# A change to a kernel

A Trainium2 kernel in raw Bass. Each change is traced through the code before it is run; then its result is given, and at the end why.

## The inputs

From the reference program:

~~~python
kernel_name = 'mk_seq_preln_d2_jaxref_r4_95ff60'
~~~

The reference program's inputs, by name, type and shape:

~~~text
L0_attn_x: float32 [4, 1024, 256]
L0_attn_Wq: float32 [512, 256]
L0_attn_Wkv_down: float32 [64, 256]
L0_attn_Wk_up: float32 [512, 64]
L0_attn_Wv_up: float32 [512, 64]
L0_attn_Wo: float32 [256, 512]
L0_ffn_w1_w: float32 [1024, 256]
L0_ffn_w1_s: float32 [1024]
L0_ffn_w2_w: float32 [1024, 256]
L0_ffn_w2_s: float32 [1024]
L0_ffn_h1_w: float32 [1024, 1024]
L0_ffn_h1_s: float32 [1024]
L0_ffn_h2_w: float32 [1024, 1024]
L0_ffn_h2_s: float32 [1024]
L0_ffn_w3_w: float32 [256, 1024]
L0_ffn_w3_s: float32 [256]
L1_attn_wq: float32 [256, 256]
L1_attn_wk: float32 [256, 256]
L1_attn_wv: float32 [256, 256]
L1_attn_wo: float32 [256, 256]
L1_ffn_w_gate: int32 [768, 256]
L1_ffn_w_up: int32 [768, 256]
L1_ffn_w_down: int32 [256, 768]
~~~

## The kernel

This version passes the check below. Parts that the changes do not touch are left out, as marked.

~~~python
from contextlib import ExitStack
import numpy as np
import concourse.bass as bass
from concourse import mybir
F32 = mybir.dt.float32
F32R = mybir.dt.float32r
I32 = mybir.dt.int32
ALU = mybir.AluOpType
ACT = mybir.ActivationFunctionType
AX = mybir.AxisListType
B, T, D = 4, 1024, 256
NT = T // 128
# ... lines 13 to 21 left out
    def sem(self, name):
        self.sems.append(self.nc.alloc_semaphore(f"s_{self.tag}_{name}"))
        return self.sems[-1]
# ... lines 25 to 39 left out
        self.eng, self.passed = eng, {}
    def wait_ge(self, sem, value):
        if self.passed.get(sem, 0) < value:
            self.passed[sem] = value
            self.eng.wait_ge(sem, value)
    def wait_free(self, ring, key):
        for sem, value in ring.freed(key):
            self.wait_ge(sem, value)
class Ring:
    def __init__(self, place, name, n, order, double=(), slots=None, before=None):
# ... lines 50 to 53 left out
        self.before = {}
        for at, key in enumerate(order):
            first, width = (slots[at] if slots else place_at % n), 2 if key[0] in double else 1
            taken = [(first + i) % n for i in range(width)]
# ... lines 58 to 64 left out
            uses[first] += 1
            self.at[key], self.full_at[key] = first, uses[first]
# ... lines 67 to 79 left out
def f32(ap):
    return ap.bitcast(F32)
def mm(pe, out, lhsT, rhs, start=True, stop=True):
    return pe.eng.matmul(out, lhsT, rhs, start=start, stop=stop, skip_group_check=True)
def products(pe, out, terms):
    for i, (w, x) in enumerate(terms):
# ... lines 86 to 89 left out
class Norm:
# ... lines 91 to 108 left out
    def load(self, sp, i, src):
        for half in range(self.halves if i else 0):
            for f in range(2):
                sp.wait_ge(*self.home(i - 1)[1].filled(("turn", i - 1, f, half)))
        for j in range(self.halves):
            sp.eng.dma_start(self.x[:, 4 * j:4 * j + 4, :], src[:, 4 * j:4 * j + 4, :]).then_inc(self.s_x[j], 16)
# ... lines 115 to 167 left out
    def turn_dve(self, dve, i, f, half):
        key = ("turn", i, f, half)
        cols = slice(512 * half, 512 * half + 512)
        dve.wait_ge(self.s_hi, self.turns(i, f, half))
        banks, ring = self.home(i)
        dve.eng.tensor_tensor(self.lo[:, f, cols], banks[ring.slot(key)][:, :], f32(self.hi[:, f, cols]),
                              ALU.subtract).then_inc(ring.free(key))
def attention_a(nc, x_in, x_out, weights, scales, c_ident, scratch, wtiles, wcopy, dtiles, dcopy, shared):
    NH, NG, NP, AHEAD = 2, 4, 6, 6
    SCALE = 64 ** -0.5
    UB = 2 * NG
    NU = B * UB
    STEPS = NU * NT
    PAIRS = STEPS // 2
    TAIL = [(B - 1, t) for t in range(NT // 2, NT)]
# ... lines 183 to 187 left out
    def norm_at(u, j):
        b, n = u // UB, 4 * (u % UB) + j
        at = (13, 14, 17, 18, 19, 20, 21)
        return (b + 1, at.index(n)) if n in at and (b + 1 < B or at.index(n) in (0, 1, 4, 5)) else None
    def turn_at(u, j):
        b, n = u // UB, 4 * (u % UB) + j - 22
        return (b + 1, n) if 0 <= n < (2 if b + 1 < B else 1) else None
    def latent_at(u, j):
        return u // UB + 1 if u // UB + 1 < B and (u % UB, j) == (6, 0) else None
    def values_at(u, j):
        return u // UB + 1 if u // UB + 1 < B and (u % UB, j) == (6, 2) else None
# ... lines 199 to 216 left out
    def out_at(u, j):
        if j == 3 and u >= NU - 2:
            return B - 1, 2 * (u - NU + 2) + 1
        if j == 1 and u >= NU - 2:
            return B - 1, 2 * (u - NU + 2)
# ... lines 222 to 224 left out
    def x_order():
# ... lines 226 to 231 left out
        for m, (u, j) in enumerate(turns()):
# ... lines 233 to 247 left out
    with ExitStack() as ctx:
# ... lines 249 to 254 left out
        norm = Norm(p, NT, [psX[:, i, :] for i in range(3)], X)
        Kh, Kl = [[p.sb(f"K{j}{i}", [128, T], F32R) for i in range(2)] for j in "hl"]
# ... lines 257 to 260 left out
        P = [p.sb(f"P{i}", [128, NH, 512]) for i in range(NP)]
        wkd = [p.sb(f"wkd{i}", [128, 2, 128], F32R) for i in range(2)]
        wq = [p.sb(f"wq{i}", [128, 2, 512], F32R) for i in range(2)]
        wo = [p.sb(f"wo{i}", [128, NG, 256], F32R) for i in range(2)]
        accd, accp = [p.sb(f"accd{i}", [128, NH, 512]) for i in range(2)], p.sb("accp", [128, NH, 512])
        mrow = [p.sb(f"mrow{i}", [NH * 4, 128], F32R) for i in range(2)]
        total = p.sb("total", [128, 512])
        wraw = p.sb("wraw", [128, NG, 320])
        rinv = [p.sb(f"rinv{i}", [128, 512]) for i in range(2)]
        ON = [p.sb(f"ON{i}", [128, NG, T]) for i in range(2)]
        osp = [[p.sb(f"osp{i}{j}", [128, NG, 128], F32R) for j in "hl"] for i in range(2)]
# ... lines 272 to 274 left out
        mraw = [p.sb(f"mraw{i}", [128, NT, NH]) for i in range(2)]
        mneg = p.sb("mneg", [128, NH, 4], F32R)
# ... lines 277 to 286 left out
        s_scores, s_exp, s_pv, s_os = p.sem("scores"), p.sem("exp"), p.sem("pv"), p.sem("os")
        s_addd, s_addp = p.sem("addd"), p.sem("addp")
        s_total, s_rcol, s_rout, s_last = p.sem("total"), p.sem("rcol"), p.sem("rout"), p.sem("last")
# ... lines 290 to 294 left out
        raw_q = flat[0].rearrange("p (g n) -> p g n", g=NG)
        raw_k = flat[1][:, 0:256].rearrange("p (g n) -> p g n", g=NG)
# ... lines 297 to 300 left out
        def unit(u):
            b, r = divmod(u, UB)
            return b, r % NG, r // NG
# ... lines 304 to 316 left out
        def scaled(b, t):
            return s_on, UB * b + (7 + t - 3 if b == B - 1 and t >= 4 else 4 * (t // 4) + 4)
        def low_done(b, t):
            return (s_old, t - 3) if b == B - 1 and t >= 4 else (s_ol, out_index(b, t) + 1)
        def sync(eng):
# ... lines 322 to 330 left out
            for i, n in enumerate(("w1_s", "w2_s", "h1_s", "h2_s")):
                sp.eng.dma_start(shared.scol[:, i, :], scales[n]).then_inc(s_scales, 16)
            sp.eng.dma_start(shared.s3, scales["w3_s"]).then_inc(s_scales, 16)
            def load_next():
                for f in range(2):
                    for half in range(2):
                        sp.wait_ge(*X.filled(("turn", B - 1, f, half)))
# ... lines 338 to 340 left out
            def move_rows(u):
# ... lines 342 to 345 left out
                for h in range(NH):
                    sp.eng.dma_start(f32(M[u % 3][64 * h:64 * h + 1, :]), f32(mrow[u % 2][4 * h:4 * h + 4, :])).then_inc(s_rows[u % 3], 16)
            def move_sums(u):
                sp.wait_ge(*X.emptied(("sums", u)))
                sp.wait_ge(s_rout, 16 * u)
                for h in range(NH):
                    sp.eng.dma_start(rcol[64 * h:64 * h + 64, :], total[64 * h:64 * h + 1, :]).then_inc(s_total, 16)
            def move_inverse(u):
# ... lines 354 to 357 left out
                sp.eng.dma_start(scratch[u % 2].rearrange("h (p c) -> (h p) c", c=8), rcol[:, :]).then_inc(s_rout, 16)
                sp.wait_ge(s_rout, 16 * (u + 1))
                for h in range(NH):
                    sp.eng.dma_start(rinv[u % 2][64 * h:64 * h + 64, :], scratch[u % 2][h].partition_broadcast(64)).then_inc(s_rinv[u % 2], 16)
# ... lines 362 to 381 left out
            for m, (u, j) in enumerate(turns()):
# ... lines 383 to 388 left out
                if load_at(u, j) == B:
# ... lines 390 to 408 left out
            for i in range(4):
                sp.wait_ge(s_store[i], 16 * B * NT // 4)
# ... lines 411 to 413 left out
        def scalar(eng):
            act = Engine(eng)
            def latent_high(b, half):
                key, cols = ("latent", b, half), slice(512 * half, 512 * half + 512)
# ... lines 418 to 421 left out
                act.eng.activation(Kh[b % 2][:, cols], bank(key), ACT.Copy).then_inc(s_lathi)
# ... lines 423 to 434 left out
            def keep_rows(u):
# ... lines 436 to 439 left out
                act.eng.activation(mrow[u % 2][:, :], bank(key)[0:NH * 4, 0:128], ACT.Copy).then_inc(X.free(key))
# ... lines 441 to 449 left out
            def keep_out(u):
# ... lines 451 to 455 left out
                act.eng.activation(ON[b % 2][:, g, 512 * half:512 * half + 512], psO[:, :], ACT.Copy).then_inc(s_os)
            def keep_sums(u):
                key = ("sums", u)
                act.wait_ge(*X.filled(key))
                act.wait_ge(s_total, 32 * u)
                act.eng.activation(total[:, :], bank(key), ACT.Copy).then_inc(X.free(key))
            def out_high(b, t):
# ... lines 463 to 466 left out
                act.eng.activation(osp[t % 2][0][:, :, :], ON[b % 2][:, :, 128 * t:128 * t + 128], ACT.Copy).then_inc(s_oh)
# ... lines 468 to 472 left out
            for i in range(2):
                for k in range(2):
                    to = wq[0][:, k, :].rearrange("p (g i n) -> p g i n", g=NG, i=2)[:, :, i, :]
                    act.eng.activation(to, psS[i][:, k, 0:256].rearrange("p (g n) -> p g n", g=NG), ACT.Copy).then_inc(s_whi)
# ... lines 477 to 484 left out
            def way_high(i):
                rows, g = slice(64 * (i % 2), 64 * (i % 2) + 64), slice(2 * (i // 2), 2 * (i // 2) + 2)
                act.wait_ge(*X.filled(("way", i)))
                act.eng.activation(wo[0][rows, g, :], bank(("way", i))[rows, :].rearrange("p (g n) -> p g n", g=2), ACT.Copy).then_inc(s_way)
            def next_high(f):
                key = ("turn", B, f, 0)
# ... lines 491 to 497 left out
            for m, (u, j) in enumerate(turns()):
# ... lines 499 to 511 left out
                if turn_at(u, j):
                    for f in range(2):
                        if turn_at(u, j)[0] < B:
# ... lines 515 to 531 left out
        def vector(eng):
# ... lines 533 to 538 left out
            for h in range(NH):
                dve.eng.memset(f32(spread[64 * h:64 * h + 1, :]), 1.0).then_inc(s_fill)
            def norm_step(b, i):
                if i < 4:
                    norm.stats(dve, b, 2 * i, 2 * i + 2)
                elif i == 4:
                    norm.eps(dve, b, 4 if b == B else NT)
                elif i == 5:
                    norm.offset(dve, b)
            def latent_low(b, half):
                key, cols = ("latent", b, half), slice(512 * half, 512 * half + 512)
                dve.wait_ge(s_lathi, 2 * b + half + 1)
                dve.eng.tensor_tensor(Kl[b % 2][:, cols], bank(key), f32(Kh[b % 2][:, cols]), ALU.subtract).then_inc(X.free(key))
# ... lines 552 to 555 left out
            def reduce(n):
# ... lines 557 to 562 left out
                else:
                    dve.wait_ge(*X.filled(key))
                    first = X.slot(key)
                    if first < 2:
                        dve.eng.tensor_reduce(mraw[u % 2][:, t, :], psX[:, first:first + 2, :], AX.X, ALU.max).then_inc(X.free(key))
# ... lines 568 to 592 left out
            def invert(u):
                dve.wait_ge(s_total, 32 * (u + 1))
                dve.eng.reciprocal(rcol[:, :], rcol[:, :]).then_inc(s_rcol)
            def out_low(b, t):
                cols = slice(128 * t, 128 * t + 128)
                dve.wait_ge(s_oh, out_index(b, t) + 1)
                dve.eng.tensor_tensor(osp[t % 2][1][:, :, :], ON[b % 2][:, :, cols], f32(osp[t % 2][0][:, :, :]), ALU.subtract).then_inc(s_old)
            def next_low(f):
                key = ("turn", B, f, 0)
# ... lines 602 to 634 left out
            for i in range(2):
                for k in range(2):
                    dve.wait_ge(s_whi, 2 + 2 * i + k)
                    to, hi = [w[:, k, :].rearrange("p (g i n) -> p g i n", g=NG, i=2)[:, :, i, :] for w in (wq[1], f32(wq[0]))]
                    dve.eng.tensor_tensor(to, psS[i][:, k, 0:256].rearrange("p (g n) -> p g n", g=NG), hi, ALU.subtract).then_inc(s_wlo)
# ... lines 640 to 645 left out
            def way_low(i):
                rows, g = slice(64 * (i % 2), 64 * (i % 2) + 64), slice(2 * (i // 2), 2 * (i // 2) + 2)
# ... lines 648 to 653 left out
            for m, (u, j) in enumerate(turns()):
# ... lines 655 to 665 left out
                if turn_at(u, j):
                    for f in range(2):
                        if turn_at(u, j)[0] < B:
# ... lines 669 to 688 left out
            for t in range(4):
                cols = slice(128 * t, 128 * t + 128)
                ins = dve.eng.reciprocal(rinv[1][:, cols], bank(key)[:, cols])
# ... lines 692 to 697 left out
        def gpsimd(eng):
# ... lines 699 to 701 left out
            def scale_out(u):
                b, g, half = unit(u)
                to = ON[b % 2][:, g, 512 * half:512 * half + 512]
# ... lines 705 to 722 left out
            def out_low(b, t):
                cols = slice(128 * t, 128 * t + 128)
                pool.wait_ge(s_oh, out_index(b, t) + 1)
                pool.eng.tensor_tensor(osp[t % 2][1][:, :, :], ON[b % 2][:, :, cols], f32(osp[t % 2][0][:, :, :]), ALU.subtract).then_inc(s_ol)
            for m, (u, j) in enumerate(turns()):
# ... lines 728 to 739 left out
            for t in range(4):
                to, cols = ON[1][:, NG - 1, 512 + 128 * t:640 + 128 * t], slice(128 * t, 128 * t + 128)
                pool.wait_ge(*((s_last, t + 1) if t < 3 else X.emptied(("sums", NU - 1))))
                pool.eng.tensor_tensor(to, to, rinv[1][:, cols], ALU.mult).then_inc(s_on)
        def tensor(eng):
            pe = Engine(eng)
            def latent(b, half):
                key, cols = ("latent", b, half), slice(512 * half, 512 * half + 512)
                pe.wait_free(X, key)
                norm.parts_ready(pe, b, half)
                terms = [x for f in range(2) for x in hilo((wkd[0][:, f, :], wkd[1][:, f, :]), (norm.hi[:, f, cols], norm.lo[:, f, cols]))]
                products(pe, bank(key), terms).then_inc(X.full(key))
            def query(u):
                b, g, half = unit(u)
                key, cols, m = ("q", u), slice(512 * half, 512 * half + 512), slice(128 * g, 128 * g + 128)
                pe.wait_free(X, key)
                norm.parts_ready(pe, b, half)
                terms = [x for f in range(2) for x in hilo((wq[0][:, f, m], wq[1][:, f, m]), (norm.hi[:, f, cols], norm.lo[:, f, cols]))]
# ... lines 758 to 767 left out
            def maxima(n):
# ... lines 769 to 780 left out
                for h in range(NH):
                    rows = slice(64 * h, 64 * h + 64)
                    ins = mm(pe, max_bank(n, h), Qh[u % 3][rows, 128 * q:128 * q + 128], kt[rows, 512 * kh:512 * kh + 512])
                ins.then_inc(X.full(key) if early_banks(n) is None else s_early)
            def max_rows(u):
# ... lines 786 to 788 left out
                mm(pe, bank(key)[0:NH * 4, 0:128], mneg[:, :, :].rearrange("p h q -> p (h q)"), identr[:, :]).then_inc(X.full(key))
            def scores(n):
                u, t = divmod(n, NT)
                b, cols = u // UB, slice(128 * t, 128 * t + 128)
# ... lines 793 to 797 left out
                terms = ((Kh[b % 2], cols, Qh[u % 3]), (Kh[b % 2], cols, Ql[u % 3]), (Kl[b % 2], cols, Qh[u % 3]), (spread, slice(0, 128), M[u % 3]))
                for i, (w, c, x) in enumerate(terms):
                    for h in range(NH):
                        rows = slice(64 * h, 64 * h + 64)
                        ins = mm(pe, psS[n % 2][:, h, :], w[rows, c], x[rows, :], i == 0, i == 3)
                ins.then_inc(s_scores)
            def weigh(n):
# ... lines 805 to 810 left out
                for h in range(NH):
                    ins = mm(pe, psO[64 * h:64 * h + 64, :], V[b % 2][:, t, :], P[n % NP][:, h, :], t == 0, t == NT - 1)
                ins.then_inc(s_pv)
            def sums(u):
# ... lines 815 to 819 left out
                for i, acc in enumerate(terms):
                    for h in range(NH):
                        ins = mm(pe, bank(key)[64 * h:64 * h + 64, :], ones[:, :], acc[:, h, :], i == 0, i == len(terms) - 1)
                ins.then_inc(X.full(key))
            def way(i):
                key, rows = ("way", i), slice(64 * (i % 2), 64 * (i % 2) + 64)
# ... lines 826 to 831 left out
            def project_out(b, t):
# ... lines 833 to 836 left out
                terms = [x for g in range(NG) for x in ((oh[:, g, :], wo[0][:, g, :]), (ol[:, g, :], wo[0][:, g, :]), (oh[:, g, :], wo[1][:, g, :]))]
# ... lines 838 to 840 left out
            for k in range(2):
                for g in range(NG):
                    for i in range(2):
                        rows = slice(64 * i, 64 * i + 64)
# ... lines 845 to 864 left out
            for m, (u, j) in enumerate(turns()):
# ... lines 866 to 911 left out
def tokens(ap, block):
    b, o = divmod(block * 512, T)
    return ap[b, o:o + 512].rearrange("(t p) d -> p t d", p=128)
def ffn_attention_ffn(nc, x_in, x_mid, x_att, x_out, attn, wcopy, dcopy, c_rope, scratch, shared):
    NB, MT, PER, SLOTS = 8, HID0 // 128, 22, 64
    WFREE = NB * PER
    NH, NG = 4, 4
    SCALE = 16 ** -0.5
    UB = 2 * NG
    NU = B * UB
    HALVES = NU * NT * 2
    START, ML, XR = NB * SLOTS, 24, 6
# ... lines 924 to 930 stand in the diff
    VALUES = {28: 0, 32: 1, 36: 2, 40: 3}
    B_LOAD, B_STATS, B_SCALE, B_TURN = 25, 32, 36, (46, 50)
    SPLIT, OUT = (127, 131, 135, 139, 143, 147, 151, 155), 3
    SUMS, INVERT, INVERSES, SPREAD, NORMALISE = 2, 7, 8, 11, 14
    D_LOAD, D_STATS, D_SCALE, D_TURN = LAST - 124, LAST - 114, LAST - 112, (LAST - 24, LAST - 20)
    NORMS = [("b", 1), ("c", 0)] + [x for k in range(1, NB - 1) for x in (("b", k + 1), ("c", k))] + [("c", NB - 1)] + [("d", k) for k in range(NB)]
    norm_of = {x: i for i, x in enumerate(NORMS)}
# ... lines 938 to 941 left out
    def weigh_at(H):
        n, part = divmod(H - START - 2, 2)
        return (n, part) if 0 <= n < HALVES // 2 else None
# ... lines 945 to 961 left out
    def split_at(H):
        for b in range(B):
# ... lines 964 to 966 left out
    def ended_unit_at(H, slot):
        u, hh = divmod(H - START, 16)
        return u - 1 if hh == slot and 0 <= u - 1 < NU else None
# ... lines 970 to 988 left out
        if H in D_TURN:
# ... lines 990 to 1006 left out
        for H in range(LAST, END):
# ... lines 1008 to 1020 left out
        if H in (D_STATS, D_SCALE):
# ... lines 1022 to 1034 left out
        for H in range(END):
# ... lines 1036 to 1050 left out
    nth = {x[1:]: i for i, x in enumerate(x for x in x_order() if x[0] == "project")}
# ... lines 1052 to 1057 left out
    res_of = {x: i for i, x in enumerate(residuals)}
    with ExitStack() as ctx:
# ... lines 1060 to 1071 left out
        norm = Norm(p, 4, psX, X, {norm_of["d", k]: (psD, Dr) for k in range(1, NB)}, parts=(shared.hi, shared.lo))
        KT = [p.sb(f"K{i}", [128, 2, T], F32R) for i in range(2)]
        QT = [p.sb(f"Q{i}", [128, 2, 512], F32R) for i in range(3)]
# ... lines 1075 to 1078 left out
        qk, t1, t2 = p.sb("qk", [128, 512]), p.sb("t1", [128, 512]), p.sb("t2", [128, 512])
        comp = p.sb("comp", [128, 2, 512], F32R)
        mrow = [p.sb(f"mrow{i}", [16, 128], F32R) for i in range(2)]
        OS = p.sb("OS", [128, 512])
        ON = p.sb("ON", [128, 2, T])
# ... lines 1084 to 1087 left out
        yt = [p.sb(f"yt{i}", [128, 512]) for i in range(2)]
        xres = [p.sb(f"xres{i}", [128, 256]) for i in range(XR)]
        mraw, mneg = [p.sb(f"mraw{i}", [128, 16, 2]) for i in range(2)], p.sb("mneg", [128, 2, 8], F32R)
        total, rinv = p.sb("total", [128, 16]), p.sb("rinv", [128, 16])
        norm.small_tiles(p)
        wd = [comp[:, j // 2, 256 * (j % 2):256 * (j % 2) + 256] for j in range(4)] + [wr["q"][0][:, j, :] for j in range(2)]
        def last_gate_weights(m, which):
            cols = [1536 * which + 768 * j + 128 * m for j in range(2)]
            return [wt[(WFREE + c // 1024) % 3][:, c % 1024:c % 1024 + 128] for c in cols]
        s_fill = p.sem("fill")
        s_raw, s_rope = [p.sem(f"raw{i}") for i in range(4)], p.sem("rope")
        s_whi, s_wlo = p.sem("whi"), p.sem("wlo")
        s_qk, s_rot, s_chi, s_clo, s_sent = p.sem("qk"), p.sem("rot"), p.sem("chi"), p.sem("clo"), p.sem("sent")
        s_vsent, s_V = [p.sem(f"vsent{i}") for i in range(2)], [p.sem(f"V{t}") for t in range(NT)]
        s_K, s_Q = [p.sem(f"K{i}") for i in range(2)], [p.sem(f"Q{i}") for i in range(3)]
        s_max, s_rows = p.sem("max"), [p.sem(f"rows{i}") for i in range(3)]
        s_pv, s_os = p.sem("pv"), p.sem("os")
        s_total, s_rinv, s_rout, s_spread = p.sem("total"), p.sem("rinv"), p.sem("rout"), [p.sem(f"spread{i}") for i in range(2)]
        s_heads, s_norm = [p.sem(f"heads{i}") for i in range(2)], [p.sem(f"norm{i}") for i in range(2)]
        s_oh, s_ol = p.sem("oh"), p.sem("ol")
        s_w, s_wd = [p.sem(f"w{i}") for i in range(3)], p.sem("wd")
        s_dhi, s_dlo = p.sem("dhi"), p.sem("dlo")
        s_hi, s_lo = p.sem("hi"), p.sem("lo")
        s_xres, s_store = [p.sem(f"xres{i}") for i in range(XR)], [p.sem(f"store{i}") for i in range(XR)]
        names = ("q", "k", "v", "wo")
        raw = [x[:, :, :].rearrange("p a n -> p (a n)")[:, 0:512].rearrange("p (k n) -> p k n", k=2) for x in P[:3]] + [ON[:, 0, 0:512].rearrange("p (k n) -> p k n", k=2)]
        def unit(u):
            b, r = divmod(u, UB)
            return b, r // 2, r % 2
# ... lines 1117 to 1127 stand in the diff
            return NT * b + t
        def heads_of(u):
            b, g, half = unit(u)
            return 64 * (g % 2), g // 2, slice(512 * half, 512 * half + 512)
        def tile_of_tokens(ap, x):
# ... lines 1133 to 1163 left out
        def sync(eng):
# ... lines 1165 to 1167 left out
                    return
                if i >= 3:
                    sp.wait_ge(*Y.filled(last_of(i - 3)))
                sp.eng.dma_start(f32(wt[i % 3][:, :]), wcopy[i % PER]).then_inc(s_w[i % 3], 16)
            def load_last_gates(i):
# ... lines 1173 to 1179 stand in the diff
                r = res_of[x]
                if r >= XR:
                    sp.wait_ge(s_store[r % XR], 16 * (r // XR))
                if x[0] == "last":
                    sp.wait_ge(*stored(("out", x[1] // 2, 4 * (x[1] % 2) + x[2])))
                src = before_of(x)
                sp.eng.dma_start(xres[r % XR][:, :], src).then_inc(s_xres[r % XR], 16)
# ... lines 1187 to 1190 left out
            def load_rope(kk):
                if kk:
                    sp.wait_ge(s_rot, 3 * nth[kk - 1, "q", 1] + 3)
                half = kk % 2
# ... lines 1195 to 1200 left out
                elif which == "d":
                    for t in range(4):
                        sp.wait_ge(*stored(("out", k // 2, 4 * (k % 2) + t)))
                norm.load(sp, i, tokens({"b": x_in, "c": x_mid, "d": x_att}[which], k))
# ... lines 1205 to 1212 stand in the diff
                sp.wait_ge(*X.emptied(("values", kk, t)))
                sp.eng.dma_start(scratch["v"][b][4 * half + t], vstage[i % 2][:, :]).then_inc(s_vsent[i % 2], 16)
            def fetch_values(b, t):
                i = 8 * b + t
                sp.wait_ge(s_vsent[i % 2], 16 * (i // 2 + 1))
                if b:
                    sp.wait_ge(s_pv, NT * (UB * b - 1) + t + 1)
                else:
# ... lines 1221 to 1231 stand in the diff
                    sp.wait_ge(*sent(2 * b + half, "k", g // 2))
                if gi >= 2:
# ... lines 1234 to 1247 stand in the diff
                    sp.wait_ge(*R.filled(("scores", 16 * (u - 2) - 1)))
                for h in range(2):
                    sp.eng.dma_start(f32(QT[u % 3][64 * h + 48:64 * h + 49, :, :]), f32(mrow[u % 2][8 * h:8 * h + 8, :])).then_inc(s_rows[u % 3], 16)
# ... lines 1251 to 1269 stand in the diff
                sp.wait_ge(s_rout, 16 * (u + 1))
# ... lines 1271 to 1279 stand in the diff
            load_rope(0)
            for H in range(END):
                (k, s), h = divmod(H, SLOTS), H - START
                for i in weights_done_at(H - 1):
# ... lines 1284 to 1295 left out
                    send(*send_at(H)[1:])
                gi, u = (h + 32) // 32, (h + 32) // 16
                if (h + 32) % 32 == 0 and 0 <= gi < B * NG:
                    fetch_key(gi)
                if (h + 32) % 16 == 0 and 0 <= u < NU:
                    fetch_query(u)
                if ended_unit_at(H, SUMS) is not None:
                    move_sums(ended_unit_at(H, SUMS))
                    move_heads(ended_unit_at(H, SUMS))
                if ended_unit_at(H, INVERSES) is not None:
                    move_inverses(ended_unit_at(H, INVERSES))
                if ended_unit_at(H, SPREAD) is not None:
                    spread_inverses(ended_unit_at(H, SPREAD))
                b, t = (h + 12) // 128, (h + 12) % 128 // 2
                if h % 2 == 0 and 0 <= b < B and t < NT:
                    fetch_values(b, t)
                if s == C_LOAD and 1 <= k <= NB:
                    load_norm(norm_of["c", k - 1])
                if s == B_LOAD and 1 <= k and k + 1 < NB:
# ... lines 1315 to 1330 left out
        def scalar(eng):
# ... lines 1332 to 1340 left out
                elif h == 0:
                    act.wait_ge(s_wlo, len(names))
                elif h == 3:
                    act.wait_ge(*Y.emptied(("up", NB - 1, MT - 1)))
                act.eng.activation(P[h % 4][:, :, :], pair(key)[:, :, :], ACT.Exp, scale=SCALE).then_inc(R.free(key))
            def keep_out(u):
# ... lines 1347 to 1354 stand in the diff
                act.wait_ge(*X.filled(x))
                if i:
                    act.wait_ge(s_rot, 3 * i - 2)
                act.eng.activation(qk[:, :], psX[0][:, :], ACT.Copy).then_inc(s_qk)
# ... lines 1359 to 1365 stand in the diff
                act.wait_ge(*X.filled(key))
                if i >= 2:
                    act.wait_ge(s_vsent[i % 2], 16 * (i // 2))
                act.eng.activation(vstage[i % 2][:, :], psX[0][:, 0:256], ACT.Copy).then_inc(X.free(key))
            def keep_rows(u):
# ... lines 1371 to 1375 left out
            def out_high(b, t):
                i = out_index(b, t)
                act.wait_ge(s_norm[t // 4], 2 * b + 2)
                if i >= 2:
                    act.wait_ge(*X.filled(("out", *divmod(i - 2, NT))))
                act.eng.activation(osp[t % 2][0][:, :, :], ON[:, :, 128 * t:128 * t + 128], ACT.Copy).then_inc(s_oh)
            def gate_high(key):
                dst, m = into(key)
                act.wait_ge(*Y.emptied(key))
                act.eng.activation(act_buf[dst][0][:, m, :], xf[fs(key) % 2][:, :], ACT.Copy).then_inc(s_hi)
            def leave(key):
# ... lines 1387 to 1393 left out
                elif key[0] == "hidden":
                    (dst, m), scale = into(key), scol[:, 2 + key[2], key[3]:key[3] + 1]
                    act.wait_ge(s_lo, fs(key) - 1)
                    act.eng.activation(act_buf[dst][0][:, m, :], bank[:, :], ACT.Gelu, scale=scale).then_inc(s_hi)
                    act.eng.activation(xf[fs(key) % 2][:, :], bank[:, :], ACT.Gelu, scale=scale).then_inc(Y.free(key))
                elif key[0] == "down":
                    if key[1]:
                        act.wait_ge(*X.filled(("back", key[1] - 1, 3)))
                    act.eng.activation(yt[key[2]][:, :], bank[:, :], ACT.Copy, scale=s3[:, key[2]:key[2] + 1]).then_inc(Y.free(key))
# ... lines 1403 to 1455 left out
        def vector(eng):
            dve = Engine(eng)
            def norm_step(i, part):
                if part == 0:
# ... lines 1460 to 1476 left out
            def swap(kk, what, j):
                x, i = ("project", kk, what, j), nth[kk, what, j]
                dve.wait_ge(s_qk, i + 1)
                if i:
# ... lines 1481 to 1487 stand in the diff
                n = names[i]
                dve.wait_ge(s_whi, i + 1)
                dve.eng.tensor_tensor(wr[n][1][:, :, :], raw[i], f32(wr[n][0][:, :, :]), ALU.subtract).then_inc(s_wlo)
            def fill(i):
                if i < 10:
                    tile, h = (KT + QT)[i // 2], i % 2
# ... lines 1494 to 1521 left out
            for H in range(END):
# ... lines 1523 to 1531 left out
                if ended_unit_at(H, INVERT) is not None:
                    invert(ended_unit_at(H, INVERT))
# ... lines 1534 to 1550 left out
        def gpsimd(eng):
            pool = Engine(eng)
            norm.fill(pool)
            def low(key):
                dst, m = into(key)
                pool.wait_ge(s_hi, fs(key) + 1)
                pool.wait_ge(*Y.emptied(key))
                pool.eng.tensor_tensor(act_buf[dst][1][:, m, :], xf[fs(key) % 2][:, :], f32(act_buf[dst][0][:, m, :]), ALU.subtract).then_inc(s_lo)
            def rotate(kk, what, j):
                i = nth[kk, what, j]
                pool.wait_ge(s_qk, i + 1)
                pool.wait_ge(s_rope, 16 * (kk + 1))
                if i:
                    pool.wait_ge(s_clo, i)
                pool.eng.tensor_tensor(t1[:, :], qk[:, :], rope[:, 0, :], ALU.mult).then_inc(s_rot)
                pool.wait_ge(*X.emptied(("project", kk, what, j)))
                pool.eng.tensor_tensor(t2[:, :], t2[:, :], rope[:, 1, :], ALU.mult).then_inc(s_rot)
                pool.wait_ge(s_rot, 3 * i + 2)
                pool.eng.tensor_tensor(t1[:, :], t1[:, :], t2[:, :], ALU.add).then_inc(s_rot)
            def send_low(kk, what, j):
                i = nth[kk, what, j]
                pool.wait_ge(s_chi, i + 1)
# ... lines 1573 to 1580 stand in the diff
                pool.wait_ge(s_oh, i + 1)
                if i >= 2:
                    pool.wait_ge(*X.filled(("out", *divmod(i - 2, NT))))
                pool.eng.tensor_tensor(osp[t % 2][1][:, :, :], ON[:, :, 128 * t:128 * t + 128], f32(osp[t % 2][0][:, :, :]), ALU.subtract).then_inc(s_ol)
            def last_low(k, m):
# ... lines 1586 to 1588 left out
            for H in range(END):
# ... lines 1590 to 1596 left out
                if ended_unit_at(H, NORMALISE) is not None:
                    b, g, half = unit(ended_unit_at(H, NORMALISE))
# ... lines 1599 to 1609 left out
        def tensor(eng):
            pe = Engine(eng)
            def product(k, q, exact):
                key, at, n = tile_of(k, q)
                i = PER * k + q // 16
                w, j, part = weights_of(i), at // 2, at % 2
# ... lines 1616 to 1618 left out
                if key[0] in ("gate", "up"):
# ... lines 1620 to 1622 left out
                    rhs = (norm.hi, norm.lo)[part][:, j, :]
                else:
                    src = key[2] if key[0] == "hidden" else 0
                    base = 24 * k + {"hidden": 8 * key[2], "down": 16}[key[0]]
                    pe.wait_ge(s_lo, base + j + 1)
                    lhsT, rhs = w[:, j, :], act_buf[src][part][:, j, :]
# ... lines 1629 to 1633 left out
            def back(key):
# ... lines 1635 to 1638 left out
                for f in range(2):
                    ins = pe.eng.transpose(psX[0][:, 128 * f:128 * f + 128], yt[f][:, 128 * t:128 * t + 128], ident[:, :])
                ins.then_inc(X.full(key))
            def project(key):
                _, kk, what, j = key
                w, m = wr[what], slice(128 * j, 128 * j + 128)
                pe.wait_free(X, key)
                norm.parts_ready(pe, norm_of["c", kk], 0)
                terms = [y for f in range(2) for y in hilo((w[0][:, f, m], w[1][:, f, m]), (norm.hi[:, f, :], norm.lo[:, f, :]))]
                products(pe, psX[0][:, :], terms).then_inc(X.full(key))
            def values(key):
                cols = slice(128 * key[2], 128 * key[2] + 128)
                pe.wait_free(X, key)
                terms = [(x[:, f, cols], w[:, f, :]) for f in range(2)
                         for x, w in ((norm.hi, wr["v"][0]), (norm.lo, wr["v"][0]), (norm.hi, wr["v"][1]))]
                products(pe, psX[0][:, 0:256], terms).then_inc(X.full(key))
            def maxima(k):
# ... lines 1656 to 1660 left out
                for h in range(2):
                    rows = slice(64 * h, 64 * h + 48)
                    ins = mm(pe, pair(key)[:, h, :], QT[u % 3][rows, i, 128 * q:128 * q + 128], KT[u // 2 % 2][rows, i, 512 * kh:512 * kh + 512])
# ... lines 1664 to 1668 left out
            def scores(h):
# ... lines 1670 to 1673 left out
                for j in range(2):
                    rows = slice(64 * j, 64 * j + 64)
                    ins = mm(pe, pair(key)[:, j, :], KT[u // 2 % 2][rows, i, 128 * t:128 * t + 128], QT[u % 3][rows, i, :])
                ins.then_inc(R.full(key))
            def weigh(n, part):
                u, t = divmod(n, NT)
                b, g, _ = unit(u)
                cols = slice(256 * part, 256 * part + 256)
# ... lines 1682 to 1686 left out
                for i in range(NH):
                    ins = mm(pe, psO[32 * i:32 * i + 17, cols], V[:, t, :, g * NH + i], P[(2 * n + i // 2) % 4][:, i % 2, cols], (t, part) == (0, 0), t == NT - 1)
                if part == 1:
# ... lines 1690 to 1711 left out
            def last_pair(k, m, exact):
                for which, name in enumerate(("dgate", "dup")):
# ... lines 1714 to 1718 left out
                    for j, w in enumerate(last_gate_weights(m, which)):
                        for part, x in enumerate((norm.hi, norm.lo)):
                            terms = (w, x[:, j, :]) if exact else (f32(w), f32(x[:, j, :]))
                            ins = mm(pe, psD[Dr.slot(key)], *terms, (j, part) == (0, 0), (j, part) == (1, 1))
                    ins.then_inc(Dr.full(key))
            def last_down(k, t, exact):
                key, cols = ("last", k, t), slice(128 * t, 128 * t + 128)
# ... lines 1726 to 1728 left out
                for j in range(LT):
                    for part in range(2):
                        terms = act_buf[k % 2][part][:, j, cols], wd[j]
                        terms = terms if exact else [f32(x) for x in terms]
                        ins = mm(pe, psD[Dr.slot(key)][:, 0:256], *terms, (j, part) == (0, 0), (j, part) == (LT - 1, 1))
# ... lines 1734 to 1768 left out
            block.scalar(scalar)
            block.vector(vector)
            block.gpsimd(gpsimd)
            block.tensor(tensor)
# ... lines 1773 to 1779 stand in the diff
    wcopy = nc.dram_tensor("wcopy", [22, 128, 1024], F32, kind="Internal").ap()
    dcopy = nc.dram_tensor("dcopy", [5, 128, 1024], F32, kind="Internal").ap()
    with ExitStack() as ctx:
        shared = Shared(nc, ctx)
        attention_a(nc, ins["L0_attn_x"], d["x1"], {n: ins[f"L0_attn_{n}"] for n in ("Wq", "Wkv_down", "Wk_up", "Wv_up", "Wo")},
                    {n: ins[f"L0_ffn_{n}"] for n in ("w1_s", "w2_s", "h1_s", "h2_s", "w3_s")}, ins["c_ident"], sums,
                    ins["L0_ffn_tiles"], wcopy, ins["L1_ffn_tiles"], dcopy, shared)
        ffn_attention_ffn(nc, d["x1"], d["x2"], d["x3"], out,
                          {n[1:] if len(n) == 2 and n != "wo" else n: ins[f"L1_attn_{n}"] for n in ("wq", "wk", "wv", "wo")},
                          wcopy, dcopy, ins["c_rope"], scratch, shared)
def shape_constants():
    inv = (1.0 / 10000.0 ** (np.arange(0, 16, 2, dtype=np.float32) / np.float32(16))).astype(np.float32)
    ang = np.outer(np.arange(T, dtype=np.float32), inv).astype(np.float32)
    cos, sin = np.cos(ang.astype(np.float64)), np.sin(ang.astype(np.float64))
    rope = np.zeros((2, 128, T), np.float32)
# ... lines 1795 to 1801 left out
def last_tiles(gate, up, down):
    rows = [np.asarray(w).T.reshape(-1, 128, w.shape[0]).transpose(1, 0, 2).reshape(128, -1) for w in (gate, up, down)]
    return np.ascontiguousarray(np.concatenate(rows + [np.zeros((128, 512), np.int32)], 1).reshape(128, 5, 1024).transpose(1, 0, 2))
def weight_tiles(w1, w2, h1, h2, w3):
    rows = [np.asarray(w).T.reshape(-1, 128, w.shape[0]).transpose(1, 0, 2) for w in (w1, w2, h1, h2, w3)]
# ... lines 1807 to 1809 left out
def lay_out(inputs):
    arrays = {"L0_attn_x": np.ascontiguousarray(inputs["L0_attn_x"])}
    for n, a in inputs.items():
# ... lines 1813 to 1819 left out
        elif n == "L1_attn_wv":
            arrays[n] = np.ascontiguousarray(a.T.reshape(D, 16, 16).transpose(0, 2, 1).reshape(D, D))
        elif a.ndim == 2:
            arrays[n] = np.ascontiguousarray(a.T)
        else:
            arrays[n] = np.ascontiguousarray(a.reshape(-1, 128).T)
# ... lines 1826 to 1829 left out
def kernel(**inputs):
# ... lines 1831 to 1834 left out
    ins = {n: nc.dram_tensor(f"in_{n}", a.shape, mybir.dt.from_np(a.dtype), kind="ExternalInput").ap() for n, a in arrays.items()}
    out = nc.dram_tensor("out_x", (B, T, D), F32, kind="ExternalOutput").ap()
# ... lines 1837 to 1839 left out
~~~

## The check

Each version is built for the chip and then run in the instruction-level simulator with its race detector on. The run must end, and the outputs must be finite and agree with the reference within bounds. A version can fail by a data race, a semaphore race, a deadlock, NaN or inf, wrong values, a read of memory that it has not written, or a refusal by the build. The simulator fills memory that was never written with NaN and refuses most reads of bytes that still belong to an earlier tile.

## Change 1, to the kernel above

~~~diff
--- before.py
+++ after.py
@@ -924,7 +924,6 @@
     LAST, LT, SC = START + HALVES, HID1 // 128, float(np.float32(1.0 / 127.0))
     END = LAST + 8 * NB + 6
     PAIRS = [i ^ 1 for i in range(32)]
-    QUERY_PARTS, KEY_PARTS = (0, 1, 0), (0, 0, 1)
     BACK = (2, 4, 6, 8)
     C_LOAD, C_STATS, C_SCALE, C_TURN = 10, 15, 18, (22, 24)
     PROJECT = {26: ("k", 0), 30: ("q", 0), 34: ("k", 1), 38: ("q", 1)}
@@ -1117,11 +1116,11 @@
         def pair(key):
             return banks[:, 2 * R.slot(key):2 * R.slot(key) + 2, :]
         def sent(kk, what, j):
-            return s_sent, 16 * (nth[kk, what, j] + 1)
+            return s_sent, 48 * (nth[kk, what, j] + 1)
         def key_fetched(gi):
-            return s_K[gi % 2], 96 * (gi // 2 + 1)
+            return s_K[gi % 2], 32 * (gi // 2 + 1)
         def query_fetched(u):
-            return s_Q[u % 3], 96 * (u // 3 + 1)
+            return s_Q[u % 3], 32 * (u // 3 + 1)
         def values_fetched(b, t):
             return s_V[t], 16 * (b + 1)
         def out_index(b, t):
@@ -1173,7 +1172,7 @@
                 sp.wait_ge(*Y.filled(last_of(WFREE + i - 3)))
                 sp.eng.dma_start(f32(wt[(WFREE + i) % 3][:, :]), dcopy[i]).then_inc(s_w[(WFREE + i) % 3], 16)
             def load_last_back():
-                sp.wait_ge(s_sent, 16 * len(nth))
+                sp.wait_ge(s_sent, 48 * len(nth))
                 sp.eng.dma_start(f32(comp[:, :, :]).rearrange("p a n -> p (a n)"), dcopy[3]).then_inc(s_wd, 16)
                 sp.eng.dma_start(f32(wr["q"][0][:, :, :]).rearrange("p a n -> p (a n)"), dcopy[4][:, 0:512]).then_inc(s_wd, 16)
             def load_residual(x):
@@ -1205,8 +1204,9 @@
             def send(kk, what, j):
                 i, (b, half) = nth[kk, what, j], divmod(kk, 2)
                 sp.wait_ge(s_clo, i + 1)
-                dst = scratch[what][b][:, 128 * j:128 * j + 128, 512 * half:512 * half + 512].rearrange("s p n -> p s n")
-                sp.eng.dma_start(dst, f32(comp[:, :, :])).then_inc(s_sent, 16)
+                dst = scratch[what][b][8 * j:8 * j + 8, :, :, 512 * half:512 * half + 512]
+                for s, part in enumerate((0, 1, 0) if what == "q" else (0, 0, 1)):
+                    sp.eng.dma_start(dst[:, s, :, :], f32(comp[:, part, :])).then_inc(s_sent, 16)
             def send_values(kk, t):
                 b, half = divmod(kk, 2)
                 i = 4 * kk + t
@@ -1221,11 +1221,9 @@
                     sp.wait_ge(s_fill, 12)
                 sp.eng.dma_start(V[:, t, 0:16, :].rearrange("p d h -> p (d h)"), scratch["v"][b][t]).then_inc(s_V[t], 16)
             def fetch(tile, src, sem):
-                for i, part in enumerate(src):
-                    heads = part.rearrange("(i h r) n -> h r i n", i=2, h=2)
-                    for h in range(2):
-                        rows = slice(64 * h + 16 * i, 64 * h + 16 * i + 16)
-                        sp.eng.dma_start(f32(tile[rows, :, :]), heads[h]).then_inc(sem, 16)
+                heads = src.rearrange("(i h) s r n -> h (s r) i n", h=2)
+                for h in range(2):
+                    sp.eng.dma_start(f32(tile[64 * h:64 * h + 48, :, :]), heads[h]).then_inc(sem, 16)
             def fetch_key(gi):
                 b, g = divmod(gi, NG)
                 for half in range(2):
@@ -1234,14 +1232,14 @@
                     sp.wait_ge(*R.filled(("scores", 32 * (gi - 1) - 1)))
                 else:
                     sp.wait_ge(s_fill, 12)
-                fetch(KT[gi % 2], [scratch["k"][b][i, 64 * g:64 * g + 64, :] for i in KEY_PARTS], s_K[gi % 2])
+                fetch(KT[gi % 2], scratch["k"][b][4 * g:4 * g + 4], s_K[gi % 2])
             def fetch_query(u):
                 b, g, half = unit(u)
                 sp.wait_ge(*sent(2 * b + half, "q", g // 2))
                 if u >= 3:
                     sp.wait_ge(*R.filled(("scores", 16 * (u - 2) - 1)))
                 cols = slice(512 * half, 512 * half + 512)
-                fetch(QT[u % 3], [scratch["q"][b][i, 64 * g:64 * g + 64, cols] for i in QUERY_PARTS], s_Q[u % 3])
+                fetch(QT[u % 3], scratch["q"][b][4 * g:4 * g + 4, :, :, cols], s_Q[u % 3])
             def move_rows(u):
                 sp.wait_ge(*X.emptied(("rows", u)))
                 if u >= 3:
@@ -1251,19 +1249,17 @@
             def move_sums(u):
                 sp.wait_ge(s_os, u + 1)
                 sp.wait_ge(s_rinv, u)
-                for i in range(NH):
-                    sp.eng.dma_start(total[32 * i:32 * i + 32, :], OS[32 * i + 16:32 * i + 17, :]).then_inc(s_total, 16)
+                sp.eng.dma_start(total[:, :], OS[:, :].rearrange("(i r) n -> i r n", i=NH)[:, 16, :]).then_inc(s_total, 16)
             def move_heads(u):
                 (first, f, cols), (b, g, half) = heads_of(u), unit(u)
                 if b:
                     sp.wait_ge(s_ol, out_index(b - 1, 4 * half + 4))
                 sp.wait_ge(s_norm[half], (NG * b + g) // 2)
-                for i in range(NH):
-                    sp.eng.dma_start(ON[first + 16 * i:first + 16 * i + 16, f, cols], OS[32 * i:32 * i + 16, :]).then_inc(s_heads[half], 16)
+                sp.eng.dma_start(ON[first:first + 64, f, cols], OS[:, :].rearrange("(i r) n -> i r n", i=NH)[:, 0:16, :]).then_inc(s_heads[half], 16)
             def move_inverses(u):
                 sp.wait_ge(s_rinv, u + 1)
                 if u >= 2:
-                    sp.wait_ge(s_spread[u % 2], 64 * (u // 2))
+                    sp.wait_ge(s_spread[u % 2], 16 * (u // 2))
                 sp.eng.dma_start(scratch["inv"][u % 2].rearrange("h (p c) -> (h p) c", c=16), rinv[:, :]).then_inc(s_rout, 16)
             def spread_inverses(u):
                 (first, _, _), (b, g, half) = heads_of(u), unit(u)
@@ -1271,9 +1267,8 @@
                 sp.wait_ge(s_norm[half], (NG * b + g) // 2)
                 if u < 2:
                     sp.wait_ge(*X.filled(("back", NB - 1, 3)))
-                for i in range(NH):
-                    rows = slice(first + 16 * i, first + 16 * i + 16)
-                    sp.eng.dma_start(yt[half][rows, :], scratch["inv"][u % 2][i].partition_broadcast(16)).then_inc(s_spread[half], 16)
+                wide = scratch["inv"][u % 2].rearrange("h (o n) -> h o n", o=1).to_broadcast([NH, 16, 512])
+                sp.eng.dma_start(yt[half][first:first + 64, :], wide).then_inc(s_spread[half], 16)
             load_norm(0)
             for i, n in enumerate(names):
                 sp.eng.dma_start(raw[i], attn[n].rearrange("(k p) n -> p k n", p=128)).then_inc(s_raw[i], 16)
@@ -1347,8 +1342,8 @@
                 act.wait_ge(s_pv, NT * (u + 1))
                 if u:
                     half = (u - 1) % 2
-                    act.wait_ge(s_total, 64 * u)
-                    act.wait_ge(s_heads[half], 64 * ((u - 1) // 2 + 1))
+                    act.wait_ge(s_total, 16 * u)
+                    act.wait_ge(s_heads[half], 16 * ((u - 1) // 2 + 1))
                 act.eng.activation(OS[:, :], psO[:, :], ACT.Copy).then_inc(s_os)
             def keep_projection(kk, what, j):
                 i, x = nth[kk, what, j], ("project", kk, what, j)
@@ -1359,7 +1354,7 @@
             def send_high(kk, what, j):
                 i = nth[kk, what, j]
                 act.wait_ge(s_rot, 3 * i + 3)
-                act.wait_ge(s_sent, 16 * i)
+                act.wait_ge(s_sent, 48 * i)
                 act.eng.activation(comp[:, 0, :], t1[:, :], ACT.Copy).then_inc(s_chi)
             def keep_values(kk, t):
                 key, i = ("values", kk, t), 4 * kk + t
@@ -1481,7 +1476,7 @@
                     dve.wait_ge(s_rot, 3 * i)
                 dve.eng.stream_shuffle(t2[:, :], psX[0][:, :], PAIRS).then_inc(X.free(x))
             def invert(u):
-                dve.wait_ge(s_total, 64 * (u + 1))
+                dve.wait_ge(s_total, 16 * (u + 1))
                 dve.wait_ge(s_rout, 16 * u)
                 dve.eng.reciprocal(rinv[:, :], total[:, :]).then_inc(s_rinv)
             def weight_low(i):
@@ -1573,8 +1568,8 @@
                 pool.eng.tensor_tensor(comp[:, 1, :], t1[:, :], f32(comp[:, 0, :]), ALU.subtract).then_inc(s_clo)
             def normalise(b, f, half):
                 cols = slice(512 * half, 512 * half + 512)
-                pool.wait_ge(s_heads[half], 64 * (NG * b + 2 * f + 2))
-                pool.wait_ge(s_spread[half], 64 * (NG * b + 2 * f + 2))
+                pool.wait_ge(s_heads[half], 16 * (NG * b + 2 * f + 2))
+                pool.wait_ge(s_spread[half], 16 * (NG * b + 2 * f + 2))
                 pool.eng.tensor_tensor(ON[:, f, cols], ON[:, f, cols], yt[half][:, :], ALU.mult).then_inc(s_norm[half])
             def out_low(b, t):
                 i = out_index(b, t)
@@ -1773,7 +1768,7 @@
         p.done()
 def build(nc, ins, out):
     d = {n: nc.dram_tensor(n, [B, T, D], F32, kind="Internal").ap() for n in ("x1", "x2", "x3")}
-    scratch = {n: [nc.dram_tensor(f"bounce_{n}{i}", [2, 256, T], F32, kind="Internal").ap() for i in range(B)] for n in "qk"}
+    scratch = {n: [nc.dram_tensor(f"bounce_{n}{i}", [16, 3, 16, T], F32, kind="Internal").ap() for i in range(B)] for n in "qk"}
     scratch["v"] = [nc.dram_tensor(f"bounce_v{i}", [NT, 128, 256], F32, kind="Internal").ap() for i in range(B)]
     scratch["inv"] = [nc.dram_tensor(f"inverses{i}", [4, 512], F32, kind="Internal").ap() for i in range(2)]
     sums = [nc.dram_tensor(f"sums{i}", [2, 512], F32, kind="Internal").ap() for i in range(2)]
~~~

### Trace

1. Hunks, in order.
- `QUERY_PARTS, KEY_PARTS` deleted.
- `sent` counts 48 per send; `key_fetched` and `query_fetched` count 32 per fetch.
- `load_last_back` waits for `48 * len(nth)`.
- `send`: three DMAs from `comp` into a `[16, 3, 16, T]` scratch.
- `fetch`: two DMAs of 48 rows into `KT`/`QT` instead of six of 16; both callers pass the new scratch.
- `move_sums`: one DMA, `total` from four rows of `OS`.
- `move_heads`: one DMA, `ON` from 4 x 16 rows of `OS`.
- `move_inverses`: threshold 16 instead of 64.
- `spread_inverses`: one broadcast DMA into `yt`.
- `keep_out`, `send_high`, `invert`, `normalise`: thresholds rescaled.
- `build`: new shape of `bounce_q`/`bounce_k`.

2. Deleted names. The printed readers of `QUERY_PARTS` and `KEY_PARTS` were the two `fetch` calls, and both are rewritten. The new tuples `(0, 1, 0)` for q and `(0, 0, 1)` for k carry the same values.

3. Send layout. For j=0, `dst = scratch[what][b][0:8, :, :, cols]`, and `dst[:, s, :, :]` is `[8, 16, 512]`, 65536 elements. The source `comp[:, part, :]` is `[128, 512]`, also 65536. Partition p goes to head p//16, row p%16. For j=1 the heads are 8..15. On the SBUF side dim 0 is the partition and steps one row; the split dims are in DRAM. Unequal shapes with equal counts already occur in `rcol[64 * h:64 * h + 64, :]` from `total[64 * h:64 * h + 1, :]`. Both views cover the same elements in the same order.

4. Fetch layout. The old row was 64g + 32i + 16h + r, placed at tile row 64h + 16s + r. The new source takes heads 4g..4g+3, split `(i h)`, so head 4g+2i+h, row r: the same row. `(s r)` merges because the s stride is 16T and the r stride is T, also when `cols` cuts n. The result per h is `[48, 2, n]` into `tile[64 * h:64 * h + 48, :, :]`. Row 48, filled by `move_rows`, stays outside. Are all three s slots written before the fetch? `sent` requires 48 x (index+1), which includes the three DMAs of that send. They are.

5. `s_sent` sharing. Could a later send's partial increments fill an earlier count? Send i waits for `s_clo >= i + 1`; that low half follows `send_high` i, which waits for `s_sent >= 48 * i`. For i=0 the wait is 0; for i=1 it is 48, the most that send 0 can give. With 32 entries in `nth`, the last send raises the count to 1536, which is what `load_last_back` awaits. One send is outstanding at a time, so no foreign increment meets a threshold. The same wait protects `comp` from overwrite until all three reads finish.

6. `s_K`, `s_Q`. Two DMAs of 16 give 32. gi=0 and gi=1 wait for 32 on separate semaphores; gi=2 waits for 64. u=0, 1, 2 wait for 32, u=3 for 64. Fetch gi=2 follows `R.filled(("scores", 31))` for gi=1, by which time the earlier use of its buffer has been fetched and consumed. The counts balance.

7. `s_total`. One DMA per unit: `invert(u)` awaits 16(u+1) and `keep_out(u)` awaits 16u. For u=0, 16 and no wait; for u=31, 512 and 496. `move_sums(u)` waits for `s_os >= u + 1`, and `keep_out(u)` awaited the earlier total, so units do not overlap.

8. `s_heads`, `s_spread`. half = u % 2. For u=2, `move_inverses` waits for `s_spread[0] >= 16`, the spread of u=0. `normalise` for b=0, f=0 waits for 32, which are g=0 and g=1; for b=3, f=1 it is 16 x 16 = 256, all 16 units of that half. `keep_out(3)` waits for `s_heads[0] >= 32`, units 0 and 2. Rescaling is complete in the printed lines.

9. `move_sums` addressing. `OS` viewed `(i r) n` with i=4, indexed at r=16, gives dims [32 rows, 4], [1, 512]. Only dim 0 moves across partitions, 16, 48, 80, 112. 2048 elements land in `total[:, :]`, `[128, 16]`, so row i covers partitions 32i..32i+31, as before. The strided partition step sits in dim 0, the dim from which the DMA takes the partition, so this one reads the intended rows.

10. `spread_inverses`. The DRAM source is `[4, 512]` widened to `[4, 16, 512]` with a step of 0 in the middle; a source may repeat. The destination `yt[half][first:first + 64, :]` is 64 rows from one leading dim. Row first+16i+r receives head i, equal to the four old DMAs. Its waits on `s_rout` and `s_norm` remain.

11. `move_heads` addressing. The source is `OS[:, :].rearrange("(i r) n -> i r n", i=NH)[:, 0:16, :]`. With a row of 512 fp32, the pattern is [32 x 512, 4], [512, 16], [1, 512]. Can i and r merge into one partition dim? The i step is 32 rows and r counts only 16, so they cannot. The r dim therefore steps whole partitions in a non-leading position. What does the DMA do with that? The Trainium skill's DMA page says an SBUF-side pattern whose non-leading dim steps whole partitions builds and runs but mis-addresses: the partition comes from dim 0 only, and later steps run on inside that partition's row.

12. Following u=0. i=0 selects partition 0. r=0 reads bytes 0..2047 of `OS` there. r=1 starts 2048 bytes on, past the end of the `[128, 512]` tensor; r=15 starts 30720 bytes on. Intended were partitions 1..15 at the same offset. The allocation after `OS` is `ON`, 8 KiB per partition. If it lies next, r=1 reads `ON[0, 0, 0:512]`, which staged raw `wo`, and r=2 reads `ON[0, 0, 512:1024]`, for which no printed line has a write before unit 0. The SBUF page states the same for a contiguous run past the row's end. The removed code used `OS[32 * i:32 * i + 16, :]`, a single leading partition dim, which avoided this.

13. Does any line close it? `s_os` orders the copy into `OS`, but does not change which bytes the DMA reads. The DMA is issued on SP with no shape register on its destination, so the exception for such destinations does not apply. `normalise` then multiplies these values and `out_high` passes them to the output projection. One doubt remains: a simulator that resolves the pattern by flat row indexing would move to the next partition and read exactly the intended 64 rows, in which case nothing else found above fails.

14. Weighing. Counts, scratch layout, broadcast and the four-row sum copy all hold. The single fault candidate is the `move_heads` source, met at the first unit on every schedule. Followed by the chip's rule, it reads past `OS` into other tensors, partly bytes without a printed write, so the expected failure is an out-of-place read, with NaN or wrong values as its consequence. A pass remains quite possible if the addressing is resolved flat.

Verdict before the run: it reads memory that it has not written, or goes out of bounds (chance of passing: 46 in 100).

### Result

The version was refused by the build.

~~~text
AssertionError: Cannot rearrange SBTensorHandle or PSumTensorHandle across different partitions
  line 1782, in build: ffn_attention_ffn(nc, d["x1"], d["x2"], d["x3"], out,
  line 1763, in ffn_attention_ffn: block.sync(sync)
  line 1298, in sync: move_sums(ended_unit_at(H, SUMS))
  line 1252, in move_sums: sp.eng.dma_start(total[:, :], OS[:, :].rearrange("(i r) n -> i r n", i=NH)[:, 16, :]).then_inc(s_total, 16)
~~~

## Trying a fix

The message says that an SBUF tensor may not be rearranged across partitions. At line 1252 `move_sums` splits the 128 partitions of `OS` with `"(i r) n -> i r n"`. The build refuses that view itself, before `[:, 16, :]` reduces it to the four rows 16, 48, 80 and 112. Step 9 judged only the addresses left after indexing. The change's new view set this off. `move_heads`, called right after `move_sums`, makes the same view and would be refused next; it also keeps a partition step outside dim 0. A repair has to name the rows by plain partition slices, one DMA per block of `OS`. Four DMAs of 16 raise `s_total` and `s_heads` by 64 per unit, so `keep_out`, `invert` and `normalise` must count in 64 again. The DRAM views in `send`, `fetch` and `spread_inverses` split no SBUF partition and can stay.

~~~diff
--- before.py
+++ after.py
@@ -1250,5 +1250,6 @@
                 sp.wait_ge(s_os, u + 1)
                 sp.wait_ge(s_rinv, u)
-                sp.eng.dma_start(total[:, :], OS[:, :].rearrange("(i r) n -> i r n", i=NH)[:, 16, :]).then_inc(s_total, 16)
+                for i in range(NH):
+                    sp.eng.dma_start(total[32 * i:32 * i + 32, :], OS[32 * i + 16:32 * i + 17, :]).then_inc(s_total, 16)
             def move_heads(u):
                 (first, f, cols), (b, g, half) = heads_of(u), unit(u)
@@ -1256,5 +1257,6 @@
                     sp.wait_ge(s_ol, out_index(b - 1, 4 * half + 4))
                 sp.wait_ge(s_norm[half], (NG * b + g) // 2)
-                sp.eng.dma_start(ON[first:first + 64, f, cols], OS[:, :].rearrange("(i r) n -> i r n", i=NH)[:, 0:16, :]).then_inc(s_heads[half], 16)
+                for i in range(NH):
+                    sp.eng.dma_start(ON[first + 16 * i:first + 16 * i + 16, f, cols], OS[32 * i:32 * i + 16, :]).then_inc(s_heads[half], 16)
             def move_inverses(u):
                 sp.wait_ge(s_rinv, u + 1)
@@ -1343,6 +1345,6 @@
                 if u:
                     half = (u - 1) % 2
-                    act.wait_ge(s_total, 16 * u)
-                    act.wait_ge(s_heads[half], 16 * ((u - 1) // 2 + 1))
+                    act.wait_ge(s_total, 64 * u)
+                    act.wait_ge(s_heads[half], 64 * ((u - 1) // 2 + 1))
                 act.eng.activation(OS[:, :], psO[:, :], ACT.Copy).then_inc(s_os)
             def keep_projection(kk, what, j):
@@ -1477,5 +1479,5 @@
                 dve.eng.stream_shuffle(t2[:, :], psX[0][:, :], PAIRS).then_inc(X.free(x))
             def invert(u):
-                dve.wait_ge(s_total, 16 * (u + 1))
+                dve.wait_ge(s_total, 64 * (u + 1))
                 dve.wait_ge(s_rout, 16 * u)
                 dve.eng.reciprocal(rinv[:, :], total[:, :]).then_inc(s_rinv)
@@ -1569,5 +1571,5 @@
             def normalise(b, f, half):
                 cols = slice(512 * half, 512 * half + 512)
-                pool.wait_ge(s_heads[half], 16 * (NG * b + 2 * f + 2))
+                pool.wait_ge(s_heads[half], 64 * (NG * b + 2 * f + 2))
                 pool.wait_ge(s_spread[half], 16 * (NG * b + 2 * f + 2))
                 pool.eng.tensor_tensor(ON[:, f, cols], ON[:, f, cols], yt[half][:, :], ALU.mult).then_inc(s_norm[half])
~~~

Both refused views are gone, and each slice of `OS` starts at its own partition. The counts balance: `s_total` reaches 64 per unit, and `s_heads` 64 per unit of its half, so `normalise` at b=0, f=0 awaits 128 for two units. `s_spread` stays at 16 per unit. The main risk is `spread_inverses`, which the build had not reached: its `to_broadcast` view may be refused. `send` and `fetch` had already been built, but their values and ordering had not been run. Chance of passing: 83 in 100.

The patched version passed the check.

The run confirms that the build accepts the plain slices and that the rescaled counts balance under the check; the patched version was not run on a chip. The patch cures the fault, at the price of the folds in `move_sums` and `move_heads`, now four DMAs each again. "One DMA per block" is one way, not something a repair "has to" use. The folds in `fetch` and `spread_inverses` stay, and so does the new `send`, which is no fold: the change made three DMAs of its one. "Both refused views" says too much: the build refused only the view in `move_sums` and never reached the one in `move_heads`, which is split by the same `rearrange`.

## Why change 1 failed

The builder's own assertion decides the case: the partition dim of an `SBTensorHandle` or `PSumTensorHandle` may not be split by a rearrange, whatever is selected from the view afterwards. Before the change each DMA took its rows from `OS` by a plain slice of the leading dim, so no view had to split it. DRAM has no partition dim, so the rule does not touch the rearranges there.

On a chip. The build refuses this version, so no program exists and nothing reaches a chip.

The trace in hindsight. Step 9 never asked whether the builder lets an SBUF partition dim be split. The printed SBUF rearranges keep `p` in front, as in `"p a n -> p (a n)"`, while splits of the leading dim such as `"(k p) n -> p k n"` on `attn[n]` act on DRAM tensors; that contrast was there to see.

Steps 11 to 13 did suspect the same split in `move_heads`, but as an addressing fault met at run time, and so the verdict forecast a read of unwritten memory or out of bounds. Step 11 expected such a view to build and run, as the DMA page of the Trainium skill says of the access pattern; this builder stops the rearrange earlier. The reads past `OS` in step 12 were not run, and the patched version has no such pattern. The pass by flat indexing that steps 13 and 14 left open was out of reach for the same reason.

Step 6 has a slip: for gi=2 the wait is on scores 31, the last of gi=0, not of gi=1. Its conclusion about the buffer still holds, since gi=2 takes the buffer of gi=0. Step 14 repeats the error of step 9: it says that the four-row sum copy holds and calls the `move_heads` source the single fault candidate, while the build stopped at the `move_sums` line.

To carry over. When several DMAs from an SBUF tile that is an `SBTensorHandle` are folded into one, check first that no `rearrange` splits or merges its partition dim, even if later indexing leaves a single step; this builder refuses the split itself.
